# A change to a kernel

A Trainium2 kernel in raw Bass. Each change is traced through the code before it is run; then its result is given, and at the end why.

## The inputs

The reference program's inputs, by name, type and shape:

~~~text
L0_attn_x: float32 [8, 512, 128]
L0_attn_wq: float32 [128, 128]
L0_attn_wk: float32 [128, 128]
L0_attn_wv: float32 [128, 128]
L0_attn_wo: float32 [128, 128]
L0_ffn_Wg: float32 [8, 128]
L0_ffn_W1: float32 [8, 352, 128]
L0_ffn_W2: float32 [8, 128, 352]
L0_ffn_W3: float32 [8, 352, 128]
L1_attn_Wq: float32 [128, 128]
L1_attn_Wk: float32 [128, 128]
L1_attn_Wv: float32 [128, 128]
L1_attn_lambda_params: float32 [4]
L1_attn_g1: float32 [128]
L1_attn_g2: float32 [8]
L1_attn_g3: float32 [128]
L1_attn_W1: float32 [128, 128]
L1_attn_W2: float32 [128, 128]
L1_ffn_router_w: float32 [160, 128]
L1_ffn_expert_bias: float32 [160]
L1_ffn_w_gate: float32 [160, 64, 128]
L1_ffn_w_down: float32 [160, 128, 64]
L1_ffn_w_gate_shared: float32 [64, 128]
L1_ffn_w_down_shared: float32 [128, 64]
~~~

## The kernel

This version passes the check below. Parts that the changes do not touch are left out, as marked.

~~~python
import concourse.bass as bass
from concourse import mybir
from contextlib import ExitStack
import numpy as np
F32 = mybir.dt.float32
BF16 = mybir.dt.bfloat16
I32, U32 = mybir.dt.int32, mybir.dt.uint32
ALU = mybir.AluOpType
ACT = mybir.ActivationFunctionType
AX = mybir.AxisListType
P = 128
D = 128
NB = 8
L = 512
T = L // P
H = 16
HD = D // H
HA = HD + 1
E0, HID0 = 8, 352
U0 = E0 * HID0 // P
E1, INTER = 160, 64
TOPK1 = 8
# ... lines 23 to 25 left out
Q = 4
SG = E1 // Q
MORE_PAGES = L * TOPK1 // P
# ... lines 29 to 32 left out
RX, RY, RG, RS = 3, 3, 4, 5
# ... lines 34 to 36 left out
LAMBDA_INIT = 0.8 - 0.6 * float(np.exp(-0.3 * 0))
SCALE1 = 1.0 / float(np.sqrt(D // 2))
PER_BATCH = dict(
# ... lines 40 to 48 left out
    x_loaded=16, xr_loaded=16, x1_stored=16, xn1T_stored=16, scattered=16 * T * TOPK1,
# ... lines 50 to 52 left out
class Seen:
# ... lines 54 to 56 left out
    def value(self, name, count):
        if self.reg is None:
# ... lines 59 to 66 left out
    def lag(self, name, by):
        c = self.count[name] + 1 - by
        return None if c <= 0 and self.reg is None else (self.sems[name][0], self.value(name, c))
    def bank(self, bank):
        return [self.next(n) for n in list(self.readers.pop(bank, []))]
    def loop(self, reg, first):
        self.reg, self.first, self.entry = reg, first, dict(self.count)
    def loop_end(self, trips):
        for n, (_, per) in self.sems.items():
# ... lines 76 to 83 left out
for t in range(T):
    for at, name in ((0, "qkv0"), (1, "rope"), (3, "qk_T"), (4, "qkT_copy"), (6, "scores_a"), (7, "mask_a"),
                     (9, "scores_b"), (10, "mask_b"), (11, "av"), (12, "o_norm"), (14, "o_T"), (14, "oT_copy")):
        STEPS.setdefault(31 + 13 * t + at, []).append((name, t))
    STEPS[31 + 13 * t + 4].append(("weights", t))
RES = {"res_silu", "res_gate", "res_T", "res_add", "res_norm", "res_r1", "xn1_T", "xn1T_copy", "router1", "probs1",
       "topk1a", "topk1b", "rank", "place_a", "place_b", "place_c", "weights", "scatter"}
# ... lines 91 to 123 stand in the diff
    for s in table.get(u, []):
        name, t = s if isinstance(s, tuple) else (s, 0)
        if kind(name, t) in want:
            yield name, t
def build(nc, a, out):
    ctx, first = ExitStack(), ExitStack()
    with ctx:
# ... lines 131 to 141 left out
        wgs, wds = keep("wgs", [P, INTER]), keep("wds", [INTER, D])
        wqkv1, wf1, wf2 = keep("wqkv1", [P, 3 * D]), keep("wf1", [P, D]), keep("wf2", [P, D])
        g1c, g2r, g3r, lam = keep("g1c", [P, 1]), keep("g2r", [P, HD]), keep("g3r", [P, D]), keep("lam", [P, 4])
        coef, lw = keep("coef", [P, HD]), keep("lw", [P, 4])
        g2w, g2q, g23 = keep("g2w", [P, D]), keep("g2q", [P, HD]), keep("g23", [P, D])
        ident, zero = keep("ident", [P, P]), keep("zero", [P, D])
        neg_half, pause, ppause = keep("neg_half", [P, H]), keep("pause", [P, 1]), keep("ppause", [P, 1])
        r1all, nr1all = keep("r1all", [P, NB, T]), keep("nr1all", [P, NB, T])
        w8all, idxy = keep("w8all", [P, NB, T * TOPK1]), keep("idxy", [P, NB, T * 8], U32)
# ... lines 151 to 155 left out
        before, onesb = sb("before", [P, P], BF16), sb("onesb", [P, P], BF16)
        cosr, sinr = sb("cosr", [P, T, HD]), sb("sinr", [P, T, HD])
        causal, headm, blockd = sb("causal", [P, P]), sb("headm", [P, 4]), sb("blockd", [P, H * HA])
# ... lines 159 to 166 left out
        rA, rB, rr, qk, vaug = sb("rA", [P, 2 * D]), sb("rB", [P, 2 * D]), sb("rr", [P, 2 * D]), sb("qk", [P, 2 * D]), sb("vaug", [P, H, HA])
        qkT, qm, att = sb("qkT", [P, 2 * P]), sb("qm", [P, 4, P]), sb("att", [P, 4, 4 * P])
        attf = att[:].rearrange("p g c -> p (g c)")
        dn, rc, o0, oT = sb("dn", [P, H]), sb("rc", [P, H]), sb("o0", [P, H, HD]), sb("oT", [P, L])
        state, stmp = sb("state", [P, H * HA]), sb("stmp", [P, H * HA])
# ... lines 172 to 175 left out
        w8, terms = sb("w8", [P, T, TOPK1]), sb("terms", [P, TERMS, E1])
# ... lines 177 to 188 left out
        limit, base, scr = sb("limit", [P, E1]), sb("base", [P, E1]), sb("scr", [P, E1])
# ... lines 190 to 193 left out
        xin, xsh = keep("xin", [P, L]), keep("xsh", [P, L])
        xg, xT = keep("xg", [P, RX, Q, D]), keep("xT", [P, 2, Q * P])
        h, hT = keep("h", [P, 2, Q * P]), keep("hT", [P, 2, Q * P])
        ys, y8 = keep("ys", [P, RY, Q, D]), keep("y8", [P, RG, TOPK1, D])
        neg, pos1, v1 = keep("neg", [P, T, 2 * D]), keep("pos1", [P, T, 2 * D]), keep("v1", [P, T, D])
        prod, kv, kvc = keep("prod", [P, 2, HD * D]), keep("kv", [P, 2, HD * HD]), keep("kvc", [P, 2, HD * HD])
        at1, sq, sqg = keep("at1", [P, T * H, HD]), keep("sq", [P, T * H, HD]), keep("sqg", [P, T * H, HD])
        sh2, inv = keep("sh2", [P, T * H]), keep("inv", [P, T * H])
        ms, hms, rt, rsd = (keep(n, [P, T * H + T]) for n in ("ms", "hms", "rt", "rsd"))
        bits = keep("bits", [P, T * H + T], I32)
        a1b, a1T = keep("a1b", [P, T, D]), keep("a1T", [P, L])
        gl = a1T
        s1b, sg = keep("s1b", [P, RS, T, D]), keep("sg", [INTER, L])
        x1f, og = keep("x1f", [P, T, D]), keep("og", [P, T, D])
        acc = wff[:, GZ:GZ + T * D].rearrange("p (t d) -> p t d", t=T)
        rows = dram("rows", (NJ * P, D))
        y_d = dram("y_rows", (NJ * P, D))
        tab_d = dram("tile_table", (2, JB * P), I32)
        x1_d = dram("x1_d", (NB, P, T, D))
        xn1T_d = dram("xn1T_d", (NB, P, L))
        gy = ctx.enter_context(nc.psum_tensor("GY", [P, 2, 512], F32))
        G = [gy[:, 0, :], gy[:, 1, :]]
        ps = {n: ctx.enter_context(nc.psum_tensor(n, [P, 512], F32)) for n in ("B", "V", "ACC", "U", "X0", "X1")}
        B, V = ps["B"], ps["V"]
        ACC, U, X0, X1 = ps["ACC"], ps["U"], ps["X0"], ps["X1"]
        XT, HP, HTP, A0, A1, A2 = X0, B, V, U, ACC, X1
        sems = {n: (ctx.enter_context(nc.semaphore(n)), LINKS.get(n, per)) for n, per in PER_BATCH.items()}
        sem = {n: s for n, (s, _) in sems.items()}
        loaded = {n: ctx.enter_context(nc.semaphore(f"{n}_loaded")) for n in ("small", "f0", "wg", "w1", "zeros", "tab")}
        once = {n: ctx.enter_context(nc.semaphore(n)) for n in ("const_ready", "zero_ready", "coef_in", "coef_exp", "neg_ready",
                                                                "tab_ready", "tab_out", "first_done")}
        two = {n: ctx.enter_context(nc.semaphore(n)) for n in STAGE2}
        small = [(wqkv0, "wqkv0"), (wr0, "wr0"), (ident, "ident"), (identb, "identb"), (cosr, "cosr"), (sinr, "sinr"),
                 (causal, "causal"), (headm, "headm"), (blockd, "blockd"), (wo0, "wo0"), (sel0, "sel0"),
                 (wqkv1, "wqkv1"), (wf1, "wf1"), (wf2, "wf2"), (wr1, "wr1"), (bias1, "bias1"), (g1c, "g1c"),
# ... lines 229 to 248 left out
        def _(sp):
            seen = Seen(sems)
            def load(dst, src, name):
                sp.dma_start(dst, src).then_inc(sem[name], 16)
            load(xs[:], x_v[0], "x_loaded")
            load(xr[:], x_v[0], "xr_loaded")
            for t, n in small:
                sp.dma_start(t[:], a[n]).then_inc(loaded["small"], 16)
            for t, n in ((w1_0, "w1_0"), (w3_0, "w3_0"), (w2_0, "w2_0")):
                sp.dma_start(t, a[n]).then_inc(loaded["f0"], 16)
            sp.wait_ge(once["zero_ready"], 1)
            def clear(pages_d, first, n, name):
                sp.dma_start(pages_d.rearrange("(j p) d -> p j d", p=P)[:, bass.ds(first, n), :], zero[:].unsqueeze(1).broadcast_to([P, n, D]))\
                    .then_inc(loaded[name], 16)
            clear(rows, 0, FIRST_PAGES, "zeros")
            sp.dma_start(wgz[:, 0:GZ // 2], a["wgz"][:, 0:GZ // 2]).then_inc(loaded["wg"], 16)
            for t, n in ((wd_1, "wd_1"), (wgs, "wgs"), (wds, "wds")):
                sp.dma_start(t[:], a[n]).then_inc(loaded["w1"], 16)
            def f0(b, units, want, more_x=True):
                if "res" in want:
                    sp.wait_ge(*seen.next("x1_ready"))
# ... lines 270 to 272 left out
                if "pre" in want:
                    sp.wait_ge(*seen.next("xn0_ready"))
                    if more_x:
                        load(xs[:], x_v[b + 2], "x_loaded")
                if "res" in want:
                    sp.wait_ge(*seen.next("xn1T_ready"))
# ... lines 279 to 285 left out
            with sp.Fori(3, NB - 2) as g:
# ... lines 287 to 291 left out
            sp.wait_ge(sem["acc_done"], NB)
            sp.dma_start(wgz[:, GZ // 2:GZ], a["wgz"][:, GZ // 2:GZ]).then_inc(loaded["wg"], 16)
            f0(NB, False, {"res"})
            sp.wait_ge(sem["x1_stored"], 16 * NB)
            sp.wait_ge(sem["xn1T_stored"], 16 * NB)
            sp.wait_ge(once["first_done"], 1)
            rows_v = rows.rearrange("(g p q) d -> g p q d", q=Q, p=P)
# ... lines 299 to 305 stand in the diff
                    sp.wait_ge(two["xt_ps"], n - RX + 1)
                sp.dma_start(xg[:, n % RX, :, :], rows_v[n]).then_inc(two[f"xg{n % RX}"], 16)
            def store_y(n):
                sp.wait_ge(two["y_ready"], n + 1)
                sp.dma_start(y_v[n], ys[:, n % RY, :, :]).then_inc(two[f"yst{n % RY}"], 16)
            def load_end(b):
                if b:
                    sp.wait_ge(two["sg_ps"], b)
                sp.dma_start(xsh[:], xn1T_d[b]).then_inc(two["xsh_loaded"], 16)
            def store_out(b, t0, t1, k):
                sp.wait_ge(two["out_ready"], k)
                sp.dma_start(out_v[b][:, t0:t1, :], og[:, t0:t1, :]).then_inc(two["out_stored"], 16)
                if b + 1 < NB:
                    sp.dma_start(x1f[:], x1_d[b + 1]).then_inc(two["x1f_loaded"], 16)
            load_xin(0)
            sp.wait_ge(once["tab_ready"], 1)
            sp.dma_start(tab_d.rearrange("f (k p) -> p f k", p=P), tabi[:], allow_slow_non_contiguous=True).then_inc(once["tab_out"], 16)
            sp.wait_ge(once["tab_out"], 16)
            sp.dma_start(tabs[:], tab_d.unsqueeze(0)).then_inc(loaded["tab"], 16)
            sp.wait_ge(sem["scattered"], 16 * T * TOPK1 * NB)
            sp.wait_ge(loaded["zeros"], 16 * NB)
# ... lines 327 to 332 stand in the diff
                    load_rows(s + 2)
# ... lines 334 to 353 stand in the diff
            def reuse(bank):
                for s, v in seen.bank(bank):
                    pe.wait_ge(s, v)
            def transposes(bank, src, name):
                for t in range(T):
                    last = nc.tensor.transpose(ps[bank][:, t * P:(t + 1) * P], src(t), ident[:])
                last.then_inc(sem[name], 1)
# ... lines 361 to 365 left out
            def s_router0(t):
                pe.wait_ge(*seen.next("xn0T_ready"))
                reuse("X1")
                for t in range(T):
                    last = nc.tensor.matmul(X1[:, t * E0:(t + 1) * E0], xn0Tn[:, t * P:(t + 1) * P], wr0[:], start=True, stop=True)
                last.then_inc(sem["lg0_ps"], 1)
                seen.readers["X1"] = ["e0_in"]
            def s_cw0_T(t):
# ... lines 374 to 376 left out
                for t in range(T):
                    last = nc.tensor.transpose(xb[0:3 * E0, t * P:(t + 1) * P],
                                               cwp0[:, t, :, :].rearrange("p a e -> p (a e)"), identb[:])
                last.then_inc(sem["cw0T_ps"], 1)
# ... lines 381 to 386 left out
            def s_qk_T(t):
                pe.wait_ge(*seen.next("qk0_ready"))
                reuse("X1")
                nc.tensor.transpose(X1[:, 0:P], qk[:, 0:D], ident[:])
                nc.tensor.transpose(X1[:, P:2 * P], qk[:, D:2 * D], ident[:]).then_inc(sem["qkT0_ps"], 1)
                seen.readers["X1"] = ["qkT0_ready", "qm_ready"]
            def score(g, bank):
                reuse(bank)
                nc.tensor.matmul(ps[bank][:, :], qkT[32 * g:32 * g + 32, P:2 * P], qm[32 * g:32 * g + 32, :, :],
                                 start=True, stop=True).then_inc(sem["sc_ps"], 1)
                seen.readers[bank] = ["at_ready"]
            def s_scores_a(t):
                pe.wait_ge(*seen.next("qkT0_ready"))
                pe.wait_ge(*seen.next("qm_ready"))
                if t:
                    pe.wait_ge(*seen.next("state_ready"))
                    reuse("V")
                    nc.tensor.matmul(V[:, 0:H * HA], qkT[:, 0:P], state[:], start=True, stop=False, skip_group_check=True)
# ... lines 405 to 411 left out
            def score_now(g, bank):
                nc.tensor.matmul(ps[bank][:, :], qkT[32 * g:32 * g + 32, P:2 * P], qm[32 * g:32 * g + 32, :, :],
                                 start=True, stop=True).then_inc(sem["sc_ps"], 1)
                seen.readers[bank] = []
            def s_av(t):
                pe.wait_ge(*seen.next("at_ready", 2))
                reuse("V")
                if t < T - 1:
                    nc.tensor.matmul(X0[:, 0:H * HA], qk[:, D:2 * D], vaug[:].rearrange("p h m -> p (h m)"), start=True, stop=True)
                    seen.readers["X0"] = ["state_read"]
                for h in range(H):
                    last = nc.tensor.matmul(V[:, h * HA:(h + 1) * HA], att[:, h // 4, (h % 4) * P:(h % 4 + 1) * P], vaug[:, h, :],
                                            start=(t == 0 and h == 0), stop=(h == H - 1), skip_group_check=True)
                last.then_inc(sem["av_ps"], 1)
                seen.readers["V"] = ["o0_ready"]
            def s_o_T(t):
                pe.wait_ge(*seen.next("o0_ready"))
                reuse("X1")
                nc.tensor.transpose(X1[:, 0:P], o0[:].rearrange("p h m -> p (h m)"), ident[:]).then_inc(sem["oT_ps"], 1)
# ... lines 431 to 446 left out
            def s_router1(t):
# ... lines 448 to 450 left out
                for t in range(T):
                    bank = (X0, V)[t // 2]
                    last = nc.tensor.matmul(bank[:, (t % 2) * E1:(t % 2 + 1) * E1], xn1Tn[:, t * P:(t + 1) * P], wr1[:],
                                            start=True, stop=True)
                last.then_inc(sem["lg1_ps"], 1)
                seen.readers["X0"], seen.readers["V"] = ["lg1a_ready"], ["lg1b_ready"]
            def s_rank(t):
# ... lines 458 to 465 left out
                for t in range(T):
                    last = nc.tensor.matmul(V[:, 0:E1], onesb[:], chosen[:, t, :], start=(t == 0), stop=(t == T - 1))
                last.then_inc(sem["rank_ps"], 1)
# ... lines 469 to 524 left out
            def turn(n):
# ... lines 526 to 528 left out
                for q in range(Q):
                    last = nc.tensor.transpose(XT[:, q * P:(q + 1) * P], xg[:, n % RX, q, :], ident[:])
                last.then_inc(two["xt_ps"], 1)
            def gate(n):
                if n == SG:
                    pe.wait_ge(loaded["tab"], 16)
                at = columns(0, n, (E1 + E1 // 2 - 2) * INTER) if n >= SG else None
# ... lines 536 to 540 left out
                for q in range(Q):
                    x = xT[:, n % 2, q * P:(q + 1) * P]
                    if n < SG:
                        e = n * Q + q
                        at_e = (e // 2 * 3 + e % 2 * 2) * INTER
                        half = slice(e % 2 * INTER, (e % 2 + 1) * INTER)
                        last = nc.tensor.matmul(HP[half, q // 2 * P:(q // 2 + 1) * P], wgz[:, at_e:at_e + INTER], x, start=True, stop=True)
                    else:
                        last = nc.tensor.matmul(HP[:, q * P:(q + 1) * P], x, wgz[:, bass.ds(at[q], 2 * INTER)], start=True, stop=True)
                last.then_inc(two["gt_ps"], 1)
            def turn_h(n):
# ... lines 552 to 554 left out
                for q in range(Q):
                    last = nc.tensor.transpose(HTP[:, q * P:(q + 1) * P], h[:, n % 2, q * P:(q + 1) * P], ident[:])
                last.then_inc(two["ht_ps"], 1)
            def down_first(n):
# ... lines 559 to 561 left out
                for q in range(Q):
                    e = n * Q + q
                    half = slice(e % 2 * INTER, (e % 2 + 1) * INTER)
                    last = nc.tensor.matmul(gy[:, q % 2, q // 2 * P:(q // 2 + 1) * P], h[half, n % 2, q // 2 * P:(q // 2 + 1) * P],
                                            wd_1[half, e // 2 * D:(e // 2 + 1) * D], start=True, stop=True)
                last.then_inc(two["y_ps"], 1)
            def down(n):
                at = columns(1, n, (E1 // 2 - 1) * D)
                pe.wait_ge(two["ht_ready"], n - SG + 1)
                pe.wait_ge(two["y_ready"], n if n == SG else n - 1)
                for q in range(Q):
                    last = nc.tensor.matmul(gy[:, n % 2, q * P:(q + 1) * P], hT[:, n % 2, q * P:(q + 1) * P],
# ... lines 574 to 596 stand in the diff
                for t in range(T):
                    last = nc.tensor.matmul(A0[:, t * P:(t + 1) * P], gl[:, t * P:(t + 1) * P], wf2[:], start=True, stop=True)
# ... lines 599 to 613 stand in the diff
                    turn(s)
                if 0 <= s - 1 < NG:
                    gate(s - 1)
                if 0 <= s - 2 < SG:
                    down_first(s - 2)
                if SG <= s - 2 < NG:
                    turn_h(s - 2)
                if SG <= s - 3 < NG:
                    down(s - 3)
                for name, b, t in AFTER.get(s, []):
# ... lines 624 to 626 left out
        def _(act):
            seen = Seen(sems)
            def copy(dst, src, after, name):
                if after:
                    act.wait_ge(*seen.next(after))
                nc.scalar.activation(dst, src, ACT.Copy).then_inc(sem[name], 1)
# ... lines 633 to 640 left out
            def s_rope(t):
                act.wait_ge(*seen.next("rope_ready"))
                nc.scalar.activation(qk[:], rr[:], ACT.Relu).then_inc(sem["qk0_ready"], 1)
                copy(vaug[:, :, 0:HD], X0[:, 2 * D:3 * D].rearrange("p (h m) -> p h m", h=H), None, "v0_ready")
# ... lines 645 to 651 left out
            def s_res_silu(t):
                act.wait_ge(*seen.next("acc_done"))
                nc.scalar.activation(gT[:], ACC[:, :], ACT.Silu).then_inc(sem["gT0_ready"], 1)
# ... lines 655 to 661 left out
            steps = {n[2:]: f for n, f in locals().items() if n.startswith("s_")}
# ... lines 663 to 666 left out
            def f0(b, units, want):
                for s in range(4 * U0):
                    u, part = divmod(s, 4)
                    if units and part == 1:
# ... lines 671 to 673 left out
                        nc.scalar.activation(hs[:, u % 2, :], G[u % 2][:, :], ACT.Silu).then_inc(sem["silu_ready"], 1)
# ... lines 675 to 681 left out
            def copy_x(n):
# ... lines 683 to 685 left out
                nc.scalar.activation(xT[:, n % 2, :], XT[:, :], ACT.Copy).then_inc(two["xt_ready"], 1)
            def silu(n):
# ... lines 688 to 693 left out
                nc.scalar.activation(h[:, n % 2, 0:w], HP[:, 0:w], ACT.Silu).then_inc(two["h_ready"], 1)
            def copy_h(n):
# ... lines 696 to 698 left out
                nc.scalar.activation(hT[:, n % 2, :], HTP[:, :], ACT.Copy).then_inc(two["ht_ready"], 1)
            def copy_y(n):
                act.wait_ge(two["y_ps"], n + 1)
                if n >= RY:
                    act.wait_ge(two[f"yst{n % RY}"], 16 * (n // RY))
                if n < SG:
                    nc.scalar.activation(ys[:, n % RY, :, :].rearrange("p (a b) d -> p b a d", b=2),
                                         gy[:, :, 0:2 * D].rearrange("p b (a d) -> p b a d", d=D), ACT.Copy).then_inc(two["y_ready"], 1)
                else:
# ... lines 708 to 720 stand in the diff
                nc.scalar.activation(neg[:], neg[:], ACT.Exp, scale=-1.0).then_inc(two["ex_ready"], 1)
            def d_a_T(b, t):
                act.wait_ge(two["aT_ps"], b + 1)
                nc.scalar.activation(a1T[:], A0[:, :], ACT.Copy).then_inc(two["aT_ready"], 1)
            def d_up(b, t):
                act.wait_ge(two["h1_ps"], b + 1)
                nc.scalar.activation(gl[:], A1[:, :], ACT.Gelu).then_inc(two["gl_ready"], 1)
            def d_shared_up(b, t):
                act.wait_ge(two["sg_ps"], b + 1)
                nc.scalar.activation(sg[:], A2[0:INTER, :], ACT.Silu).then_inc(two["sg_ready"], 1)
# ... lines 731 to 739 stand in the diff
                    copy_x(s)
                if 0 <= s - 1 < NG:
                    silu(s - 1)
                if SG <= s - 2 < NG:
                    copy_h(s - 2)
                if 0 <= s - 2 < SG:
                    copy_y(s - 2)
                if SG <= s - 3 < NG:
                    copy_y(s - 3)
                for name, b, t in AFTER.get(s, []):
# ... lines 750 to 752 left out
        def _(pool):
# ... lines 754 to 768 left out
            def s_scatter(t):
                pool.wait_ge(*seen.next("idx_ready"))
                waited("pool_link")
                for t in range(T):
                    for k in range(TOPK1):
                        pool.indirect_dma_start(rows, bass.IndirectOffsetOnAxis(ap=idx[:, t * 8 + k:t * 8 + k + 1], axis=0), xn1[:, t, :], None)\
                            .then_inc(sem["scattered"], 16)
            steps = {n[2:]: f for n, f in locals().items() if n.startswith("s_")}
# ... lines 777 to 789 left out
            for b in range(NB):
                groups = GATHER0 + GSTEP * b
                for r in range(RY):
                    pool.wait_ge(two[f"yst{r}"], 16 * len(range(r, groups, RY)))
                for t in range(T):
                    i = b * T + t
                    if i >= RG:
                        pool.wait_ge(two["y8_used"], i - RG + 1)
                    for k in range(TOPK1):
                        pool.indirect_dma_start(y8[:, i % RG, k, :], None, y_d[0:groups * Q * P, :], bass.IndirectOffsetOnAxis(
                            ap=idxy[:, b, t * 8 + k:t * 8 + k + 1], axis=0)).then_inc(two[f"gath{i % RG}"], 16)
        @block.vector
        def _(dve):
            seen = Seen(sems)
            LK = ["dve_link"]
            def link(ins):
                seen.next(LK[0])
                ins.then_inc(sem[LK[0]], 1)
                return ins
# ... lines 809 to 814 left out
            def ask(ins, name="rsq"):
                ins.then_inc(sem[name + "_in"], 1)
# ... lines 817 to 827 left out
            def norm_take(src, dst, name):
                take()
                for t in range(T):
                    last = nc.vector.tensor_scalar(dst[:, t, :], src[:, t, :], mv[:, t, 0:1], rs[:, t:t + 1], ALU.subtract, ALU.mult)
                last.then_inc(sem[name], 1)
# ... lines 833 to 845 left out
            def s_exp0(t):
# ... lines 847 to 850 left out
                nc.vector.tensor_tensor(l0[:], lgt, mx0[:].unsqueeze(2).broadcast_to([P, T, E0]), ALU.subtract).then_inc(sem["e0_in"], 1)
# ... lines 852 to 889 left out
            def s_qkT_copy(t):
                dve.wait_ge(*seen.next("qkT0_ready"))
                nc.vector.tensor_tensor(qm[:], qkT[:, 0:P].unsqueeze(1).broadcast_to([P, 4, P]),
                                        headm[:].unsqueeze(2).broadcast_to([P, 4, P]), ALU.mult).then_inc(sem["qm_ready"], 1)
            def mask(g):
                dve.wait_ge(*seen.next("sc_ps"))
                nc.vector.tensor_tensor(att[:, g, :].rearrange("p (r i) -> p r i", r=4),
                                        (X0, X1)[g % 2][:, :].rearrange("p (r i) -> p r i", r=4),
                                        causal[:].unsqueeze(1).broadcast_to([P, 4, P]), ALU.mult).then_inc(sem["at_ready"], 1)
# ... lines 899 to 904 left out
            def s_o_norm(t):
# ... lines 906 to 910 left out
                if t < T - 1:
                    nc.vector.tensor_tensor(stmp[:], X0[:, 0:H * HA], blockd[:], ALU.mult).then_inc(sem["state_read"], 1)
# ... lines 913 to 943 left out
            def s_probs1(t):
                dve.wait_ge(*seen.next("lg1_ps"))
                for i, (bank, done_) in enumerate(((X0, "lg1a_ready"), (V, "lg1b_ready"))):
                    nc.vector.tensor_tensor(place[:, 2 * i:2 * i + 2, :], bank[:, 0:2 * E1].rearrange("p (t e) -> p t e", t=2),
                                            bias1[:].unsqueeze(1).broadcast_to([P, 2, E1]), ALU.add).then_inc(sem[done_], 1)
# ... lines 949 to 988 left out
            def s_place_b(t):
# ... lines 990 to 997 left out
                for i, (bank, done_) in enumerate(((X0, "ranka_read"), (X1, "rankb_read"))):
                    nc.vector.tensor_tensor(place[:, 2 * i:2 * i + 2, :], bank[:, 0:2 * E1].rearrange("p (t e) -> p t e", t=2),
                                            base[:].unsqueeze(1).broadcast_to([P, 2, E1]), ALU.add).then_inc(sem[done_], 1)
# ... lines 1001 to 1042 left out
            steps = {n[2:]: f for n, f in locals().items() if n.startswith("s_")}
# ... lines 1044 to 1087 left out
            link(nc.vector.tensor_scalar(wqkv1[:], wqkv1[:], g1c[:, 0:1], None, ALU.mult))
            dve.wait_ge(once["coef_in"], 2)
            link(nc.vector.tensor_tensor(g2q[:], g2r[:], g2r[:], ALU.mult))
            link(nc.vector.tensor_copy(g2w[:].rearrange("p (h d) -> p h d", h=H), g2r[:].unsqueeze(1).broadcast_to([P, H, HD])))
# ... lines 1092 to 1098 left out
            link(nc.vector.tensor_scalar(coef[:, HD // 2:HD], coef[:, HD // 2:HD], lw[:, 1:2], None, ALU.mult))
# ... lines 1100 to 1103 left out
            link(nc.vector.tensor_scalar(nr1all[:], r1all[:], -1.0, None, ALU.mult))
# ... lines 1105 to 1112 left out
            nc.vector.tensor_scalar(tabi[:, 0, :], hj[:], float(INTER), None, ALU.mult).then_inc(once["tab_ready"], 1)
            dve.wait_ge(once["tab_ready"], 1)
            nc.vector.memset(pause[:], 0.0).then_inc(once["first_done"], 1)
            made = [0]
            def mark(ins):
                made[0] += 1
                ins.then_inc(two["mix_link"], 1)
                return made[0]
            def until(k):
                dve.wait_ge(two["mix_link"], k)
            def d_mix(b, t):
                if t == 0:
                    dve.wait_ge(two["ex_ready"], b + 1)
                    k = mark(nc.vector.scalar_tensor_tensor(pos1[:], neg[:], -1.0, pos1[:], ALU.add, ALU.add))
# ... lines 1127 to 1134 stand in the diff
                    until(k - 1 + u % 2)
                    mark(nc.vector.tensor_reduce(kv[:, u % 2, :], prod[:, u % 2, :].rearrange("p (e h) -> p e h", h=H), AX.X, ALU.add))
# ... lines 1137 to 1153 stand in the diff
            def d_rms(b, t):
                n = T * H
                gq = g2q[:].unsqueeze(1).broadcast_to([P, n, HD])
                k = mark(nc.vector.tensor_tensor(sq[:], at1[:], at1[:], ALU.mult))
                until(k)
                k = mark(nc.vector.tensor_reduce(ms[:, 0:n], sq[:], AX.X, ALU.add))
                kg = mark(nc.vector.tensor_tensor(sqg[:], sq[:], gq, ALU.mult))
                until(k)
                k = mark(nc.vector.tensor_scalar(ms[:, 0:n], ms[:, 0:n], 1.0 / HD, RMS_EPS, ALU.mult, ALU.add))
                until(kg)
                mark(nc.vector.tensor_reduce(sh2[:], sqg[:], AX.X, ALU.add))
                until(k)
                k = mark(nc.vector.reciprocal(inv[:], ms[:, 0:n]))
                until(k)
                k = mark(nc.vector.tensor_tensor(sh2[:], sh2[:], inv[:], ALU.mult))
                until(k)
                k = mark(nc.vector.tensor_reduce(ms[:, n:n + T], sh2[:].rearrange("p (t h) -> p t h", t=T), AX.X, ALU.add))
                until(k)
                k = mark(nc.vector.tensor_scalar(ms[:, n:n + T], ms[:, n:n + T], 1.0 / D, RMS_EPS, ALU.mult, ALU.add))
                until(k)
                mark(nc.vector.tensor_scalar(hms[:], ms[:], -0.5, None, ALU.mult))
                k = mark(nc.vector.tensor_scalar(bits[:], ms[:].bitcast(I32), 1, None, ALU.arith_shift_right))
                until(k)
                k = mark(nc.vector.tensor_scalar(rsd[:].bitcast(I32), bits[:], -1.0, 1597463007.0, ALU.mult, ALU.add))
                for _ in range(3):
                    until(k)
                    k = mark(nc.vector.tensor_tensor(rt[:], rsd[:], rsd[:], ALU.mult))
                    until(k)
                    k = mark(nc.vector.tensor_tensor(rt[:], rt[:], hms[:], ALU.mult))
                    until(k)
                    k = mark(nc.vector.scalar_tensor_tensor(rsd[:], rt[:], 1.5, rsd[:], ALU.add, ALU.mult))
                until(k)
                for u in range(T):
                    mark(nc.vector.scalar_tensor_tensor(sqg[:, u * H:(u + 1) * H, :].rearrange("p h d -> p (h d)"), g23[:],
                                                        rsd[:, n + u:n + u + 1], g2w[:], ALU.mult, ALU.add))
                k = mark(nc.vector.tensor_tensor(sq[:], at1[:], rsd[:, 0:n].unsqueeze(2).broadcast_to([P, n, HD]), ALU.mult))
                if b:
                    dve.wait_ge(two["s1_ready"], b)
# ... lines 1192 to 1232 stand in the diff
                    if name in steps2:
                        steps2[name](b, t)
def kernel(**inputs):
    import numpy as _np
    import concourse.bacc as _bacc
    from concourse import mybir as _mybir
    from concourse.bass_utils import run_bass_kernel_spmd as _run
    i = {k: _np.asarray(v) for k, v in inputs.items()}
    f4 = _np.float32
    import ml_dtypes
# ... lines 1243 to 1248 stand in the diff
    freqs = (_np.arange(L, dtype=f4)[:, None] * inv_freq[None, :]).astype(f4)
    cos, sin = _np.cos(freqs.astype(_np.float64)), _np.sin(freqs.astype(_np.float64))
    cosr = _np.repeat(cos, 2, axis=1)
    sinr = _np.stack([-sin, sin], axis=-1).reshape(L, HD)
    pos = _np.arange(P)
    sel0 = _np.tile((_np.arange(U0 * P)[None, :] // HID0 == _np.arange(E0)[:, None]), (3, 1))
    wgt = i["L1_ffn_w_gate"].reshape(-1, D).T.reshape(P, E1 // 2, 2, INTER)
    wgz = _np.zeros((P, E1 // 2, 3, INTER), dtype=f4)
    wgz[:, :, 0, :], wgz[:, :, 2, :] = wgt[:, :, 0, :], wgt[:, :, 1, :]
    given = {
        "x": i["L0_attn_x"].reshape(NB * L, D),
        "wqkv0": _np.concatenate([i["L0_attn_wq"], i["L0_attn_wk"], i["L0_attn_wv"]], axis=1),
        "wo0": i["L0_attn_wo"],
        "wr0": i["L0_ffn_Wg"].T,
# ... lines 1263 to 1269 stand in the diff
        "bias1": rows(i["L1_ffn_expert_bias"]),
        "g1c": i["L1_attn_g1"].reshape(P, 1),
        "g2r": rows(i["L1_attn_g2"]),
        "g3r": rows(i["L1_attn_g3"]),
        "lam": rows(i["L1_attn_lambda_params"]),
        "wgz": wgz.reshape(P, GZ),
        "wd_1": tiles(i["L1_ffn_w_down"].transpose(0, 2, 1).reshape(-1, D), E1 // 2).reshape(P, -1),
        "wgs": i["L1_ffn_w_gate_shared"].T,
        "wds": i["L1_ffn_w_down_shared"].T,
        "ident": _np.eye(P, dtype=f4),
        "identb": _np.eye(P, dtype=bf),
        "cosr": cosr.astype(f4).reshape(T, P, HD).transpose(1, 0, 2),
        "sinr": sinr.astype(f4).reshape(T, P, HD).transpose(1, 0, 2),
        "causal": (pos[:, None] <= pos[None, :]).astype(f4),
        "headm": ((pos[:, None] // HD) % 4 == _np.arange(4)[None, :]).astype(f4),
        "blockd": (pos[:, None] // HD == _np.arange(H * HA)[None, :] // HA).astype(f4),
        "sel0": sel0.astype(bf),
        "before": (pos[:, None] < pos[None, :]).astype(bf),
        "onesb": _np.ones((P, P), dtype=bf),
        "jcol": (E1 + _np.arange(JB)[None, :] * P + pos[:, None]).astype(f4),
# ... lines 1290 to 1292 left out
    for name, v in given.items():
        v = _np.ascontiguousarray(v)
# ... lines 1295 to 1299 left out
    return r.results[0]["out_dram"].reshape(NB, L, D)
~~~

## The check

Each version is built for the chip and then run in the instruction-level simulator with its race detector on. The run must end, and the outputs must be finite and agree with the reference within bounds. A version can fail by a data race, a semaphore race, a deadlock, NaN or inf, wrong values, a read of memory that it has not written, or a refusal by the build. The simulator fills memory that was never written with NaN and refuses most reads of bytes that still belong to an earlier tile.

## Change 1, to the kernel above

~~~diff
--- before.py
+++ after.py
@@ -91,33 +91,53 @@
 GZ = E1 // 2 * 3 * INTER
 STAGE2 = (
     "xg0", "xg1", "xg2", "xt_ps", "xt_ready", "gt_ps", "h_ready", "ht_ps", "ht_ready", "y_ps", "y_ready", "yst0", "yst1", "yst2",
-    "xin_loaded", "qkv_ps", "elu_ready", "ex_ready", "a_ready", "aT_ps", "aT_ready", "h1_ps", "gl_ready", "o1_ps", "s1_ready",
-    "xsh_loaded", "sg_ps", "sg_ready", "sh_ps", "gath0", "gath1", "gath2", "gath3", "y8_used", "acc_ready", "g_ready",
+    "xin_loaded", "qkv_ps", "elu_ready", "ex_ready", "mixed", "a_ready", "aT_ps", "aT_ready", "h1_ps", "gl_ready", "o1_ps", "s1_ready",
+    "xsh_loaded", "sg_ps", "sg_ready", "sh_ps", "gath0", "gath1", "gath2", "gath3", "w_ready", "y8_used", "acc_ready", "g_ready",
     "x1f_loaded", "out_ready", "out_stored", "mix_link")
 LEAD = 4
 GATHER0 = FIRST_PAGES // Q
 GSTEP = MORE_PAGES // Q
 PERIOD0 = GATHER0 + 2
-LAST_SLOT = PERIOD0 + GSTEP * NB
-def attention(b, base, tail):
-    AFTER.setdefault(base, []).append(("qkv", b, 0))
+LAST_SLOT = PERIOD0 + GSTEP * NB + 4
+AFTER = {}
+def plan(slot, *items):
+    AFTER.setdefault(slot, []).extend(items)
+def front(b, slot):
     for t in range(T):
-        AFTER.setdefault(base + t, []).append(("elu", b, t))
-    AFTER[base + T - 1].append(("exp", b, 0))
-    AFTER.setdefault(base + T, []).extend([("mix", b, 0), ("mix", b, 2), ("rms", b, 0)])
+        plan(slot + t, ("qkv", b, t), ("elu", b, t))
+    plan(slot + T - 1, ("exp", b, 0))
+def tail(b, slot):
     for i, name in enumerate(("a_T", "up", "down")):
-        AFTER.setdefault(tail[i], []).append((name, b, 0))
-AFTER = {}
-attention(0, -5, (-1, -1, -1))
+        plan(slot + i, (name, b, 0))
+front(0, -5)
+plan(-1, ("mix", 0, 0), ("mix", 0, 2), ("rms", 0, 0))
 for b in range(1, LEAD):
-    attention(b, 16 * b - 15, (16 * b - 2, 16 * b - 1, 16 * b))
+    front(b, 16 * b - 14)
+    plan(16 * b - 10, ("mix", b, 0), ("s1", b - 1, 0), ("mix", b, 2), ("rms", b, 0))
+    tail(b - 1, 17 * b - 9)
+tail(LEAD - 1, PERIOD0 + 3)
 for b in range(NB):
     base = PERIOD0 + GSTEP * b
-    if b + LEAD < NB:
-        attention(b + LEAD, base, (base + 7,) * 3)
-    AFTER.setdefault(base + 5, []).append(("shared_up", b, 0))
-    AFTER.setdefault(base + 6, []).append(("shared_down", b, 0))
-    AFTER.setdefault(base + 7, []).append(("end", b, 0))
+    more = b + LEAD < NB
+    if more:
+        front(b + LEAD, base)
+        plan(base + 4, ("mix", b + LEAD, 0))
+    if b:
+        plan(base + 4, ("finish", b - 1, 0))
+    if b <= NB - LEAD:
+        plan(base + 4, ("s1", b + LEAD - 1, 0))
+    plan(base + 3, ("shared_up", b, 0))
+    plan(base + 4, ("shared_down", b, 0))
+    plan(base + 5, ("weigh", b, 0))
+    if more:
+        plan(base + 5, ("mix", b + LEAD, 2))
+    plan(base + 7, ("weigh", b, 1))
+    if more:
+        plan(base + 8, ("rms", b + LEAD, 0))
+        tail(b + LEAD, base + 11 if b + LEAD + 1 < NB else base + 10)
+    plan(base + 9, ("weigh", b, 2))
+    plan(base + 10, ("weigh", b, 3), ("end", b, 0))
+plan(LAST_SLOT - 1, ("finish", NB - 1, 0))
 def kind(name, t):
     return "res" if name in RES else "pre"
 def beside(table, u, want):
@@ -299,7 +319,7 @@
             y_v = y_d.rearrange("(g p q) d -> g p q d", q=Q, p=P)
             def load_xin(b):
                 if b:
-                    sp.wait_ge(two["qkv_ps"], b)
+                    sp.wait_ge(two["qkv_ps"], T * b)
                 sp.dma_start(xin[:], xn1T_d[b]).then_inc(two["xin_loaded"], 16)
             def load_rows(n):
                 if n >= RX:
@@ -327,6 +347,7 @@
             load_rows(0)
             load_rows(1)
             load_end(0)
+            load_xin(1)
             sp.dma_start(x1f[:], x1_d[0]).then_inc(two["x1f_loaded"], 16)
             for s in range(LAST_SLOT):
                 if s + 2 < NG:
@@ -334,20 +355,18 @@
                 if 0 <= s - 4 < NG:
                     store_y(s - 4)
                 for name, b, t in AFTER.get(s - 1, []):
-                    if name == "qkv" and b + 1 < NB:
+                    if name == "exp" and b + 1 < NB:
                         load_xin(b + 1)
                     if name == "shared_up" and b + 1 < NB:
                         load_end(b + 1)
-                if s == 0:
-                    load_xin(1)
                 b = (s - PERIOD0) // GSTEP
-                if s >= PERIOD0 + GSTEP and (s - PERIOD0) % GSTEP == 4:
+                if s >= PERIOD0 + GSTEP and (s - PERIOD0) % GSTEP == 5 and b < NB:
                     store_out(b - 1, 0, T, b)
-            for t in range(T):
-                store_out(NB - 1, t, t + 1, NB + t)
+            store_out(NB - 1, 0, T // 2, NB)
+            store_out(NB - 1, T // 2, T, NB + 1)
             for r in range(RY):
                 sp.wait_ge(two[f"yst{r}"], 16 * len(range(r, NG, RY)))
-            sp.wait_ge(two["out_stored"], 16 * (NB - 1 + T))
+            sp.wait_ge(two["out_stored"], 16 * (NB + 1))
         @block.tensor
         def _(pe):
             seen = Seen(sems)
@@ -574,23 +593,24 @@
                                             wd_1[:, bass.ds(at[q], D)], start=True, stop=True)
                 last.then_inc(two["y_ps"], 1)
             def d_qkv(b, t):
-                pe.wait_ge(two["xin_loaded"], 16 * (b + 1))
-                if b:
-                    pe.wait_ge(two["s1_ready"], b)
-                if b > LEAD:
-                    pe.wait_ge(two["acc_ready"], b - LEAD)
-                for t in range(T):
-                    nc.tensor.matmul((A0, A1)[t // 2][:, t % 2 * 2 * D:(t % 2 + 1) * 2 * D], xin[:, t * P:(t + 1) * P],
-                                     wqkv1[:, 0:2 * D], start=True, stop=True)
-                    last = nc.tensor.matmul(A2[:, t * D:(t + 1) * D], xin[:, t * P:(t + 1) * P], wqkv1[:, 2 * D:3 * D], start=True, stop=True)
-                last.then_inc(two["qkv_ps"], 1)
+                if t == 0:
+                    pe.wait_ge(two["xin_loaded"], 16 * (b + 1))
+                if t == 0 and b >= 2:
+                    pe.wait_ge(two["s1_ready"], b - 1)
+                if t >= 2:
+                    pe.wait_ge(two["elu_ready"], T * b + t - 1)
+                nc.tensor.matmul((A0, A1)[t % 2][:, 0:3 * D], xin[:, t * P:(t + 1) * P], wqkv1[:], start=True, stop=True)\
+                    .then_inc(two["qkv_ps"], 1)
             def d_a_T(b, t):
                 pe.wait_ge(two["a_ready"], b + 1)
+                if b + 1 < NB:
+                    pe.wait_ge(two["elu_ready"], T * (b + 1) + 3)
                 for t in range(T):
                     last = nc.tensor.transpose(A0[:, t * P:(t + 1) * P], a1b[:, t, :], ident[:])
                 last.then_inc(two["aT_ps"], 1)
             def d_up(b, t):
                 pe.wait_ge(two["aT_ready"], b + 1)
+                pe.wait_ge(two["elu_ready"], T * min(b + 2, NB))
                 nc.tensor.matmul(A1[:, :], wf1[:], a1T[:], start=True, stop=True).then_inc(two["h1_ps"], 1)
             def d_down(b, t):
                 pe.wait_ge(two["gl_ready"], b + 1)
@@ -599,15 +619,21 @@
                 last.then_inc(two["o1_ps"], 1)
             def d_shared_up(b, t):
                 pe.wait_ge(two["xsh_loaded"], 16 * (b + 1))
-                pe.wait_ge(two["ex_ready"], min(b + LEAD + 1, NB))
                 if b:
-                    pe.wait_ge(two["acc_ready"], b)
+                    pe.wait_ge(two["g_ready"], b)
                 nc.tensor.matmul(A2[0:INTER, :], wgs[:], xsh[:], start=True, stop=True).then_inc(two["sg_ps"], 1)
             def d_shared_down(b, t):
                 pe.wait_ge(two["sg_ready"], b + 1)
                 for t in range(T):
                     last = nc.tensor.matmul(A2[:, t * P:(t + 1) * P], sg[0:INTER, t * P:(t + 1) * P], wds[:], start=True, stop=True)
                 last.then_inc(two["sh_ps"], 1)
+            def d_weigh(b, t):
+                i = b * T + t
+                pe.wait_ge(two["w_ready"], i + 1)
+                for k in range(TOPK1):
+                    last = nc.tensor.matmul(A2[:, t * D:(t + 1) * D], ident[:], y8[:, i % RG, k, :], start=False, stop=(k == TOPK1 - 1),
+                                            skip_group_check=True)
+                last.then_inc(two["y8_used"], 1)
             steps2 = {n[2:]: f for n, f in locals().items() if n.startswith("d_")}
             for s in range(min(AFTER), LAST_SLOT):
                 if 0 <= s < NG:
@@ -708,13 +734,13 @@
                     nc.scalar.activation(ys[:, n % RY, :, :], gy[:, n % 2, :].rearrange("p (q d) -> p q d", q=Q), ACT.Copy)\
                         .then_inc(two["y_ready"], 1)
             def d_elu(b, t):
-                act.wait_ge(two["qkv_ps"], b + 1)
-                if b and t == 0:
-                    act.wait_ge(two["a_ready"], b)
-                qk_t = (A0, A1)[t // 2][:, t % 2 * 2 * D:(t % 2 + 1) * 2 * D]
+                act.wait_ge(two["qkv_ps"], T * b + t + 1)
+                if b:
+                    act.wait_ge(two["mixed"], T // 2 * (b - 1) + t // 2 + 1)
+                qk_t = (A0, A1)[t % 2][:, 0:2 * D]
                 nc.scalar.activation(neg[:, t, :], qk_t, ACT.Relu, scale=nr1all[:, b, t:t + 1])
                 nc.scalar.activation(pos1[:, t, :], qk_t, ACT.Relu, scale=r1all[:, b, t:t + 1])
-                nc.scalar.activation(v1[:, t, :], A2[:, t * D:(t + 1) * D], ACT.Copy, scale=r1all[:, b, t:t + 1])\
+                nc.scalar.activation(v1[:, t, :], (A0, A1)[t % 2][:, 2 * D:3 * D], ACT.Copy, scale=r1all[:, b, t:t + 1])\
                     .then_inc(two["elu_ready"], 1)
             def d_exp(b, t):
                 act.wait_ge(two["elu_ready"], (b + 1) * T)
@@ -731,9 +757,14 @@
             def d_end(b, t):
                 if b:
                     act.wait_ge(two["out_stored"], 16 * b)
-                for k, (t0, t1) in enumerate(((0, T),) if b < NB - 1 else ((t, t + 1) for t in range(T))):
-                    act.wait_ge(two["acc_ready"], b + k + 1)
-                    nc.scalar.activation(og[:, t0:t1, :], acc[:, t0:t1, :], ACT.Silu).then_inc(two["g_ready"], 1)
+                if b < NB - 1:
+                    act.wait_ge(two["y8_used"], (b + 1) * T)
+                    nc.scalar.activation(og[:], A2[:, :].rearrange("p (t d) -> p t d", t=T), ACT.Silu).then_inc(two["g_ready"], 1)
+                    return
+                for t in (0, T // 2):
+                    act.wait_ge(two["y8_used"], b * T + t + T // 2)
+                    nc.scalar.activation(og[:, t:t + T // 2, :], A2[:, t * D:(t + T // 2) * D].rearrange("p (t d) -> p t d", d=D), ACT.Silu)\
+                        .then_inc(two["g_ready"], 1)
             steps2 = {n[2:]: f for n, f in locals().items() if n.startswith("d_")}
             for s in range(min(AFTER), LAST_SLOT):
                 if 0 <= s < NG:
@@ -1127,8 +1158,8 @@
                     until(k)
                 pair = (t, t + 1)
                 for u in pair:
-                    kb = pos1[:, u, D:2 * D].rearrange("p (h e) -> p e h", h=H).unsqueeze(2).broadcast_to([P, HD, HD, H])
-                    vb = v1[:, u, :].rearrange("p (h d) -> p d h", h=H).unsqueeze(1).broadcast_to([P, HD, HD, H])
+                    kb = pos1[:, u, D:2 * D].rearrange("p (e h) -> p e h", h=H).unsqueeze(2).broadcast_to([P, HD, HD, H])
+                    vb = v1[:, u, :].rearrange("p (d h) -> p d h", h=H).unsqueeze(1).broadcast_to([P, HD, HD, H])
                     mark(nc.vector.tensor_tensor(prod[:, u % 2, :].rearrange("p (e d h) -> p e d h", e=HD, d=HD), kb, vb, ALU.mult))
                 k = made[0]
                 for u in pair:
@@ -1137,17 +1168,23 @@
                 k = made[0]
                 for u in pair:
                     until(k - 1 + u % 2)
-                    mark(nc.vector.tensor_tensor(kvc[:, u % 2, :].rearrange("p (e d) -> p e d", e=HD), kv[:, u % 2, :].rearrange("p (e d) -> p e d", e=HD),
+                    mark(nc.vector.tensor_tensor(kvc[:, u % 2, :].rearrange("p (d e) -> p e d", e=HD), kv[:, u % 2, :].rearrange("p (e d) -> p e d", e=HD),
                                                  coef[:].unsqueeze(2).broadcast_to([P, HD, HD]), ALU.mult))
                 k = made[0]
                 for u in pair:
                     until(k - 1 + u % 2)
                     qb = pos1[:, u, 0:D].rearrange("p (h e) -> p h e", h=H).unsqueeze(2).broadcast_to([P, H, HD, HD])
-                    kb = kvc[:, u % 2, :].rearrange("p (e d) -> p d e", e=HD).unsqueeze(1).broadcast_to([P, H, HD, HD])
-                    mark(nc.vector.tensor_tensor(prod[:, u % 2, :].rearrange("p (h d e) -> p h d e", h=H, d=HD), qb, kb, ALU.mult))
-                k = made[0]
+                    kb = kvc[:, u % 2, :].rearrange("p (d e) -> p d e", e=HD).unsqueeze(1).broadcast_to([P, H, HD, HD])
+                    ins = nc.vector.tensor_tensor(prod[:, u % 2, :].rearrange("p (h d e) -> p h d e", h=H, d=HD), qb, kb, ALU.mult)
+                    if u == t:
+                        mark(ins)
+                    else:
+                        ins.then_inc(two["mixed"], 1)
                 for u in pair:
-                    until(k - 1 + u % 2)
+                    if u == t:
+                        until(made[0])
+                    else:
+                        dve.wait_ge(two["mixed"], T // 2 * b + t // 2 + 1)
                     mark(nc.vector.tensor_reduce(at1[:, u * H:(u + 1) * H, :].rearrange("p h d -> p (h d)"),
                                                  prod[:, u % 2, :].rearrange("p (c e) -> p c e", e=HD), AX.X, ALU.add))
                 until(made[0])
@@ -1192,41 +1229,31 @@
                 until(k)
                 nc.vector.tensor_tensor(a1b[:].rearrange("p t d -> p (t d)"), sq[:].rearrange("p h d -> p (h d)"),
                                         sqg[:].rearrange("p h d -> p (h d)"), ALU.mult).then_inc(two["a_ready"], 1)
-            def d_down(b, t):
+            def d_s1(b, t):
                 dve.wait_ge(two["a_ready"], b + 1)
                 dve.wait_ge(two["o1_ps"], b + 1)
                 nc.vector.tensor_tensor(s1b[:, b % RS, :, :], a1b[:], A0[:, :].rearrange("p (t d) -> p t d", t=T), ALU.add)\
                     .then_inc(two["s1_ready"], 1)
+            def d_weigh(b, t):
+                i = b * T + t
+                y = y8[:, i % RG, :, :]
+                dve.wait_ge(two[f"gath{i % RG}"], 16 * TOPK1 * (i // RG + 1))
+                nc.vector.tensor_tensor(y, y, w8all[:, b, t * TOPK1:(t + 1) * TOPK1].unsqueeze(2).broadcast_to([P, TOPK1, D]), ALU.mult)\
+                    .then_inc(two["w_ready"], 1)
             def finish(b, t0, t1, k):
                 dve.wait_ge(two["g_ready"], k)
                 o = og[:, t0:t1, :]
                 k = mark(nc.vector.tensor_tensor(o, o, s1b[:, b % RS, t0:t1, :], ALU.mult))
                 until(k)
                 nc.vector.tensor_tensor(o, o, x1f[:, t0:t1, :], ALU.add).then_inc(two["out_ready"], 1)
-            def d_end(b, t):
-                last = b == NB - 1
-                dve.wait_ge(two["sh_ps"], b + 1)
+            def d_finish(b, t):
                 dve.wait_ge(two["s1_ready"], b + 1)
                 dve.wait_ge(two["x1f_loaded"], 16 * (b + 1))
-                for t in range(T):
-                    i = b * T + t
-                    y = y8[:, i % RG, :, :]
-                    dve.wait_ge(two[f"gath{i % RG}"], 16 * TOPK1 * (i // RG + 1))
-                    k = mark(nc.vector.tensor_tensor(y, y, w8all[:, b, t * TOPK1:(t + 1) * TOPK1].unsqueeze(2).broadcast_to([P, TOPK1, D]), ALU.mult))
-                    until(k)
-                    if b and t == 0:
-                        dve.wait_ge(two["g_ready"], b)
-                    nc.vector.tensor_reduce(acc[:, t, :], y.rearrange("p k d -> p d k"), AX.X, ALU.add).then_inc(two["y8_used"], 1)
-                    dve.wait_ge(two["y8_used"], i + 1)
-                    ins = nc.vector.tensor_tensor(acc[:, t, :], acc[:, t, :], A2[:, t * D:(t + 1) * D], ALU.add)
-                    if last or t == T - 1:
-                        ins.then_inc(two["acc_ready"], 1)
-                    else:
-                        mark(ins)
-                    if last:
-                        finish(b, t, t + 1, NB + t)
-                if not last:
+                if b < NB - 1:
                     finish(b, 0, T, b + 1)
+                else:
+                    finish(b, 0, T // 2, NB)
+                    finish(b, T // 2, T, NB + 1)
             steps2 = {n[2:]: f for n, f in locals().items() if n.startswith("d_")}
             for s in range(min(AFTER), LAST_SLOT):
                 for name, b, t in AFTER.get(s, []):
@@ -1243,6 +1270,8 @@
     bf = ml_dtypes.bfloat16
     def tiles(w, n):
         return w.reshape(n, P, D).transpose(1, 0, 2)
+    def by_dim(w):
+        return w.reshape(H, HD, D).transpose(1, 0, 2).reshape(D, D)
     def rows(v):
         return _np.broadcast_to(v.reshape(1, -1), (P, v.size))
     inv_freq = (f4(1.0) / _np.power(f4(10000.0), _np.arange(0, HD, 2, dtype=f4) / f4(HD), dtype=f4)).astype(f4)
@@ -1263,7 +1292,7 @@
         "w1_0": i["L0_ffn_W1"].reshape(-1, D).T,
         "w3_0": i["L0_ffn_W3"].reshape(-1, D).T,
         "w2_0": tiles(i["L0_ffn_W2"].transpose(0, 2, 1).reshape(-1, D), U0),
-        "wqkv1": _np.concatenate([i["L1_attn_Wq"], i["L1_attn_Wk"], i["L1_attn_Wv"]], axis=0).T,
+        "wqkv1": _np.concatenate([i["L1_attn_Wq"], by_dim(i["L1_attn_Wk"]), by_dim(i["L1_attn_Wv"])], axis=0).T,
         "wf1": i["L1_attn_W1"].T,
         "wf2": i["L1_attn_W2"].T,
         "wr1": i["L1_ffn_router_w"].T,
~~~

### Trace

1. Inventory, in diff order.
- STAGE2 gains `mixed` and `w_ready`.
- The AFTER table is rebuilt with `front`, `tail` and new items `s1`, `weigh`, `finish`. LAST_SLOT grows by 4.
- SP: `load_xin` waits T*b, `load_xin(1)` moves before the loop, stores move to remainder 5, and the final stores become halves.
- PE: `d_qkv` is per t into A0/A1. `d_a_T` and `d_up` gain elu waits, `d_shared_up` waits `g_ready`, and `d_weigh` is new on A2.
- ACT: `d_elu` reads A0/A1 and waits `mixed`. `d_end` reads A2.
- DVE: layouts in mix change and `mixed` is incremented. `d_s1`, `d_weigh` and `d_finish` replace `d_down` and `d_end`.
- Host: `by_dim` permutes Wk and Wv.

2. Slots. GSTEP is 32 // 4 = 8. FIRST_PAGES is left out, so write PERIOD0 = p.
- Fronts 0..3 start at -5, 2, 18, 34. Fronts 4..7 start at p, p+8, p+16, p+24.
- Tails 0..2 start at 8, 25, 42, tail 3 at p+3, tails 4..6 at p+11, p+19, p+27, and tail 7 at p+34.
- DVE `s1` 0..2 sits at 6, 22, 38, and `s1` 3..7 at p+4, p+12, p+20, p+28, p+36.

3. Can DVE block PE? `s1(0)` at slot 6 waits `o1_ps` 1, made by PE at slot 10. PE slots 8 to 10 need `a_ready` 1 (rms(0), slot -1), `elu_ready` 7 and 8 (slots 4 and 5) and ACT copies. None needs a later DVE item. Middle trip: `s1(3)` at p+4 needs down(3) at p+5. In that PE list the tail was planned before `weigh(0,0)`, so `w_ready` is asked for after down(3). The same holds for down(4) at p+13 against weigh(1,0). Last: down(7) and s1(7) share p+36 with no weigh in front. No cycle appears.

4. Is A0 or A1 overwritten too early? qkv(b,2) waits 4b+1 and qkv(b,3) waits 4b+2, one elu back on the same bank. For b >= 2, qkv(b,0) waits `s1_ready` b-1. Before that s1, tail(b-2) waited `elu_ready` 4(b-1)+3 and 4b, so all elus of b-1 had read. For b = 1 no such wait is printed. The path would be gate(0) at slot 1 waiting `xt_ready`, which ACT raises after its elus; the wait in gate is in left-out lines. Width 3*D = 384 fits one bank. Slot p+3 has a_T(3) before qkv(4,3). a_T needs elu(4,2), which is a slot earlier.

5. `neg`, `pos1`, `v1`: elu(b,t) waits 2(b-1)+t//2+1. mix(b-1,0) raises `mixed` on the second product, after its k, v and q reads of columns 0 and 1. mix(b-1,2) does so for 2 and 3. For b = 7 the waits are 13, 13, 14, 14, and mix(6,*) brings the count to 14. The reduce for u = t+1 waits exactly this count, and the one for u = t waits `made[0]`. Both products are ordered.

6. Layouts: `by_dim` turns row h*HD+e into e*H+h, and kb and vb read "(e h)" and "(d h)". kvc is written through "(d e)" as p e d and read as p d e from "(d e)". These agree. The q half keeps "(h e)".

7. SP counts: exp(1) at slot 5 makes SP load xin(2) at s = 6 after `qkv_ps` 8. Stores: b = 1 at p+13 after finish(0) at p+12, and b = 7 at p+61 after finish(6) at p+60. The final total is 7 + 2 = 9 stores, and the wait is 16 * 9. `out_ready` reaches 9, and `g_ready` is 8 and then 9 for the last batch. The x1f reload follows `out_ready`. s1b with RS = 5: s1(b+4) at base+12 comes after finish(b-1) at base+4.

8. A2, one batch. PE writes `A2[0:INTER, :]`, ACT reads it and raises `sg_ready`. Then `d_shared_down` runs four matmuls into columns 0:128, 128:256, 256:384 and 384:512, each with `start=True, stop=True`. Then `d_weigh` runs eight matmuls per t with `start=False`, meant to add the weighted rows on top of the shared output. Are the written-bits of columns 0:384 still set at that point?

9. The Trainium skill's PSUM page states that a first_mm matmul clears the bits of the whole 2 KiB bank in the quadrants it writes, leaves the data, and sets bits only on its own columns. By hand over t:
- t=0 sets 0:128.
- t=1 clears the bank and sets 128:256.
- t=2 leaves 256:384 only.
- t=3 leaves 384:512 only.

weigh(b,0), k=0, with start False finds columns 0:128 clear, so it overwrites the shared result and sets the bits; k=1..7 add. weigh(b,1) and weigh(b,2) do the same in their columns. Only weigh(b,3) finds set bits and keeps the shared term. `skip_group_check=True` removes the group check's objection. The passing `s_av` relies on the bank-wide rule: for t == 0 only h = 0 has start, and the other heads must find clear bits.

10. Does anything put the shared term back? `d_end` applies Silu straight to A2, and `d_finish` multiplies by s1b and adds x1f. The old explicit add of A2 on DVE is removed. So tokens of t = 0, 1, 2 lose the shared expert in all eight batches, with finite values.

11. Another place in A2: end(7) reads columns 0:256 after `y8_used` 30, while weigh(7,2) and weigh(7,3) write columns 256:512 with no wait on that read. The columns are disjoint but the bank and quadrants are the same, and the PSUM page calls that a collision when simultaneous. Overlap depends on when gath2 and DVE's multiply finish; it is possible, not certain. For b < 7 end waits all four weighs, and shared_up(b+1) waits `g_ready`.

12. y8: DVE multiplies in place after the gather count and raises `w_ready`. PE reads after i+1 and raises `y8_used`, which Pool waits for before regathering. The operands are fp32 in SBUF with ident stationary, which is legal.

13. Weighing. The lost shared term follows from the flags on every schedule and touches three quarters of the output. The bank overlap in the last batch is a possible earlier report, if it happens in time or is judged by bank. No deadlock or build refusal was found. The forecast is finite wrong values.

Verdict before the run: it gives wrong values (chance of passing: 6 in 100).

### Result

The version failed with a data race.

~~~text
PsumBankConflict: PSUM bank conflict (core 0): PE WRITE(X1) and the earlier Activation READ(X1) both use PSUM bank 7, partitions 0-31, and nothing orders them: the earlier instruction is Activation instruction #873 and engine PE is only synchronized with Activation instructions through #872.
Prior Instruction I-10626 : ACT Activation wait:S[y8_used]>=30 out=[dt.float32@og_set:[[512, 128], [1, 256]]] in=[dt.float32@X1_set:[[512, 128], [1, 256]], 0, 1, 0] func=ActivationFunctionType.Silu  update:S[g_ready]++1
Current Instruction I-8623 :  PE Matmult wait:S[w_ready]>=31 out=[dt.float32@X1_set+256:[[512, 128], [1, 128]]] in=[dt.float32@y8_set+2048:[[4096, 128], [1, 128]], dt.float32@ident_set:[[128, 128], [1, 128]]] start_tensor_calc=False stop_tensor_calc=False tile_size=(128, 128) tile_position=(0, 0) 
~~~

## Trying a fix

Step 11: ACT #873 is end(7)'s first half (y8_used>=30, columns 0:256 of X1); PE's w_ready>=31 matmul at +256 is weigh(7,2). A `g_ready` wait must separate them, keeping both halves. Step 9's lost shared term also needs `start` only at t=0.

~~~diff
--- before.py
+++ after.py
@@ -626,8 +626,11 @@
                 pe.wait_ge(two["sg_ready"], b + 1)
                 for t in range(T):
-                    last = nc.tensor.matmul(A2[:, t * P:(t + 1) * P], sg[0:INTER, t * P:(t + 1) * P], wds[:], start=True, stop=True)
+                    last = nc.tensor.matmul(A2[:, t * P:(t + 1) * P], sg[0:INTER, t * P:(t + 1) * P], wds[:], start=(t == 0), stop=(t == T - 1),
+                                            skip_group_check=True)
                 last.then_inc(two["sh_ps"], 1)
             def d_weigh(b, t):
                 i = b * T + t
+                if i == NB * T - T // 2:
+                    pe.wait_ge(two["g_ready"], NB)
                 pe.wait_ge(two["w_ready"], i + 1)
                 for k in range(TOPK1):
~~~

ACT raises `g_ready` to 8 after needing only `y8_used` 30 and earlier stores, so PE's wait at i = 30 should not deadlock; its second half still waits for 32. With one `start`, the bits of all four column blocks stay set and the weighted rows add to the shared term. The remaining risk is a wrong value elsewhere in the regrouped mix or a final-batch ordering that the first report hid. Chance of passing: 87 in 100.

The patched version passed the check.

The run bears out both hunks together: the conflict is not reported and the outputs are within bounds, though the patched version was not run on a chip. The wait cures the race and keeps both halves. It gives up the overlap of the first half's Silu with the sums of t = 2 and 3, which one bank forbids. Neither hunk was tested alone, so the run does not isolate the `start` change; that rests on the written-bits.

## Why change 1 failed

The deciding rule is that a PSUM bank and its quadrants count, not the columns. It comes from the message and from the Trainium skill's PSUM page, by which a TensorE write and a ScalarE read of one bank and quadrant raise `PSUM_COLLISION` even at disjoint columns, and the reader mostly gets wrong data. A chip would be harmed whenever the two overlap in time.

In the original kernel PE did no weighing and ACT read `acc` in SBUF. The four `start=True` matmuls of `d_shared_down` were harmless there, since nothing accumulated in `A2` after them.

The trace in hindsight. Step 11 found the very pair and rightly called the overlap in time "possible, not certain". The false step is 13, which ranked the pair below the lost shared term and forecast wrong values. It left open whether the detector needs overlap in time or judges by bank and order. The stated check has a race detector, and step 11 had already established that the write had "no wait on that read". The missing order exists on every schedule, and a race found while running comes before an output comparison made at the end.

Steps 8 to 10 name a second fault, which the race hid. By the PSUM page's rule on written-bits it is real, but its numeric result was never run: the failing version stopped at the race, and the patched version removed both faults at once.

To carry over. When an evacuation of a PSUM bank is split so that one part is read while later matmuls still target another part, look for an order between that read and the next write to the same bank and quadrant, by a direct wait or by a chain of waits through other engines. If none exists, rank the race ahead of a wrong value seen only at the final comparison, even with disjoint columns.
